# A change to a kernel

A Trainium2 kernel in raw Bass. Each change is traced through the code before it is run; then its result is given, and at the end why.

## The inputs

From the reference program:

~~~python
kernel_name = 'mk_audio_tower_d1_tok_audfeat256_r4_bad35e'
~~~

The reference program's inputs, by name, type and shape:

~~~text
x: float32 [64, 4, 256]
L0_tok_W1: float32 [64, 4]
L0_tok_b1: float32 [64]
L0_tok_W2: float32 [64, 64]
L0_tok_b2: float32 [64]
L0_tok_W3: float32 [64, 4]
L0_tok_b3: float32 [64]
L0_tok_W4: float32 [64, 64]
L0_tok_b4: float32 [64]
L0_attn_Wq: float32 [64, 64]
L0_attn_bq: float32 [64]
L0_attn_Wk: float32 [64, 64]
L0_attn_bk: float32 [64]
L0_attn_Wv: float32 [64, 64]
L0_attn_bv: float32 [64]
L0_attn_Wg: float32 [64, 192]
L0_attn_bg: float32 [192]
L0_attn_input_bias: float32 [64]
L0_attn_norm_scale: float32 [64]
L0_ffn_Wr: float32 [64, 8]
L0_ffn_br: float32 [8]
L0_ffn_W1: float32 [8, 64, 64]
L0_ffn_b1: float32 [8, 64]
L0_ffn_g1: float32 [8, 64]
L0_ffn_be1: float32 [8, 64]
L0_ffn_m1: float32 [8, 64]
L0_ffn_v1: float32 [8, 64]
L0_ffn_W2: float32 [8, 64, 64]
L0_ffn_b2: float32 [8, 64]
L0_ffn_g2: float32 [8, 64]
L0_ffn_be2: float32 [8, 64]
L0_ffn_m2: float32 [8, 64]
L0_ffn_v2: float32 [8, 64]
L0_ffn_Wo: float32 [8, 64, 64]
L0_ffn_bo: float32 [8, 64]
~~~

## The kernel

This version passes the check below. Parts that the changes do not touch are left out, as marked.

~~~python
from contextlib import ExitStack
import concourse.bass as bass
from concourse import mybir
F32 = mybir.dt.float32
ALU = mybir.AluOpType
ACT = mybir.ActivationFunctionType
AX_X = mybir.AxisListType.X
P = 128
D = 64
T = 256
NB = 64
GB = 8
SB = GB // 2
G = NB // GB
PC = SB * T
HC = PC // 2
# ... lines 17 to 23 stand in the diff
NFC = NB // 2 * T // FC
TOK_EPS, RMS_EPS, BN_EPS = 1e-5, 1e-8, 1e-3
# ... lines 26 to 32 stand in the diff
    with ExitStack() as ctx:
        def sb(name, shape):
            return ctx.enter_context(nc.sbuf_tensor(name, shape, F32))
        def sem(name):
            return ctx.enter_context(nc.semaphore(name))
        ident = sb("ident", [P, P])
        mean_mat = sb("mean_mat", [P, P])
# ... lines 40 to 60 left out
        decay_ends = sb("decay_ends", [P, G * GB])
        X = sb("X", [4, GB * T])
        A = sb("A", [P, GB * T])
        CT = sb("CT", [P, PC])
        Z = sb("Z", [P, GB * T])
        U = sb("U", [P, GB * UW])
        UF = sb("UF", [P, GB * UW])
        SQ = sb("SQ", [P, PC])
        XC_IS = sb("XC_IS", [P, PC])
        RS_FS = sb("RS_FS", [P, PC])
        LF_UT = sb("LF_UT", [P, PC])
        LI = sb("LI", [P, PC])
        K_NN = sb("K_NN", [P, PC])
# ... lines 74 to 76 left out
        EO = sb("EO", [P, PC])
        M = sb("M", [P, SB * UW])
        NC_ = sb("NC_", [P, PC])
        HR = sb("HR", [P, PC])
        AT = sb("AT", [P, GB, 3 * C])
        ends = sb("ends", [P, GB])
        lam = sb("lam", [P, GB])
        SQL = sb("SQL", [P, PC])
        RSL = sb("RSL", [P, PC])
        zeros = sb("zeros", [P, C])
        side = sb("side", [P, 2])
        rows = SQL[0:NV, 0:P]
        bn_rows = SQL[0:NBN, P:2 * P]
        w2_raw = RSL[:, 0:P]
        w4_raw = RSL[0:D, P:2 * P]
        H1 = [A[:, 0:1024].rearrange("p (s c) -> p s c", s=2), A[:, 1024:2048].rearrange("p (s c) -> p s c", s=2)]
        H2 = [Z[:, 0:1024].rearrange("p (s c) -> p s c", s=2), Z[:, 1024:2048].rearrange("p (s c) -> p s c", s=2)]
        WM = AT[:, 0:4, 0:T]
        BOW = LF_UT[:, 0:T]
        wb = K_NN[:, :].rearrange("p (t c) -> p t c", t=2)
# ... lines 97 to 103 left out
        TB = [ctx.enter_context(nc.psum_tensor(f"TB{j}", [P, 512], F32)) for j in range(4)]
        QB = [ctx.enter_context(nc.psum_tensor(f"QB{j}", [P, 512], F32)) for j in range(4)]
# ... lines 106 to 108 left out
        Z3 = Z[:, :].rearrange("p (n c) -> p n c", c=T)
# ... lines 110 to 113 left out
        def hs(h):
            return slice(HC * h, HC * h + HC)
# ... lines 116 to 119 left out
        def hh(a, h):
            return HH[:, bass.ds(a * PC + HC * h, HC)]
        def xn2(a, h):
            return XN2[:, bass.ds(a * PC + HC * h, HC)]
        def col(name):
            i = ROWS.index(name)
            return cols[:, i:i + 1]
        def bn_cols(name):
            i = NV + BN_ROWS.index(name) * EP
            return cols[:, i:i + EP]
        neg_bf, bias_i, neg_bo, a_bias, c_bias, out_scale = (col2[:, i:i + 1] for i in range(6))
# ... lines 131 to 148 left out
        s = {n: sem(n) for n in (
            "ac_mm", "a_out", "c_out", "mix_relu", "mix_mm", "mix_add", "uf_out", "fin_mm", "fin_add", "h1_out",
            "lnc_mm", "sq_out", "xc_out", "var_mm", "rs_ln", "rs_out", "xn_out",
            "proj_mm", "f_out", "i_out", "k_out", "q_out", "v_out", "o_out", "kz_out",
            "f_abs", "f_exp", "f_log", "lf_out", "li_out", "m_out", "t1_out", "lf2_out", "lg_out",
            "o_abs", "o_exp", "o_log", "sp_out", "ee_out", "et_out",
            "fs_out", "is_out", "nc_out", "ends_out", "nd_out", "ar_out", "eu_out", "u_out", "lam_in", "lam_out",
            "ends_kept", "ik_out", "nn_out", "nq_out", "den_mm", "den_sq", "den_out",
            "at_mm", "at_out", "ut_mm", "ut_out", "av_mm", "tmp_out", "hr_a", "hr_out", "o_h",
            "sqo_out", "rms_mm", "rms_add", "rr_ln", "rr_out", "y_out", "h2_out",
            "l2c_mm", "sq2_out", "xc2_out", "var2_mm", "rs2_ln", "rs2_out", "xn2_out", "feat_out")}
# ... lines 160 to 163 left out
        def after(engine, semaphore, count):
            if not isinstance(count, int) or count > 0:
                engine.wait_ge(semaphore, count)
# ... lines 167 to 169 left out
        def _(sp):
            def load_x(g):
                return sp.dma_start(X[:, :].rearrange("d (b l) -> d b l", l=T),
                                    x[bass.ds(g * GB, GB)].rearrange("b d l -> d b l"))
# ... lines 174 to 181 left out
            for n, v in (("tok_b1", tok_b1), ("tok_b2", tok_b2), ("tok_b3", tok_b3), ("tok_b4", tok_b4), ("bq", bq),
                         ("bk", bk), ("bv", bv), ("bgi", bg[0:D]), ("bgf", bg[D:2 * D]), ("bgo", bg[2 * D:3 * D]),
                         ("input_bias", input_bias), ("norm_scale", norm_scale)):
                i = ROWS.index(n)
# ... lines 186 to 188 left out
            with sp.Fori(1, G) as g:
                sp.wait_ge(s["ac_mm"], 4 * g)
                load_x(g).then_inc(x_in, 16)
            ov = out.rearrange("(g s f n) (p r) d -> g s f p n (r d)", g=G, s=2, f=2, n=2, r=2)
            with sp.Fori(0, G) as g:
# ... lines 194 to 198 left out
            for f in range(2):
                sp.wait_ge(stored[f], 16 * 2 * G)
        @block.gpsimd
        def _(pool):
# ... lines 203 to 223 left out
            for i, v in enumerate((b1, g1, be1, m1, v1, b2, g2, be2, m2, v2)):
# ... lines 225 to 238 left out
            def turn(it, att, late):
                a, l = it - 1, it - 2
                if late:
                    for h in range(2):
                        pool.wait_ge(s["rr_out"], 2 * l + h + 1)
                        nc.gpsimd.tensor_tensor(RSL[:, hs(h)], HR[:, hs(h)], RSL[:, hs(h)], ALU.mult)\
                            .then_inc(s["y_out"], 1)
                if att:
                    pool.wait_ge(s["k_out"], 2 * a + 2)
                    pool.wait_ge(s["at_mm"], GB * a)
                    for k in range(2):
                        nc.gpsimd.tensor_tensor(KZ[:, k, :], K_NN[:, :], side[:, k:k + 1].to_broadcast([P, PC]),
                                                ALU.mult).then_inc(s["kz_out"], 1)
                    pool.wait_ge(s["m_out"], SB * a + SB)
                    nc.gpsimd.tensor_tensor(rowsof(LF_UT[:, :]), rowsof(LF_UT[:, :]), M3[:, :, 0:T], ALU.add)\
                        .then_inc(s["t1_out"], 1)
                    pool.wait_ge(s["t1_out"], a + 1)
                    nc.gpsimd.tensor_tensor(rowsof(LF_UT[:, :]), rowsof(LF_UT[:, :]), M3[:, :, 1:UW], ALU.subtract)\
# ... lines 257 to 261 left out
                    nc.gpsimd.tensor_tensor(LI[:, :], LI[:, :], NC_[:, :], ALU.add).then_inc(s["ar_out"], 1)
                    nc.gpsimd.tensor_tensor(XC_IS[:, :], XC_IS[:, :], K_NN[:, :], ALU.mult).then_inc(s["ik_out"], 1)
                    for h in range(2):
                        pool.wait_ge(s["eu_out"], a + 1)
                        pool.wait_ge(s["v_out"], 2 * a + h + 1)
                        nc.gpsimd.tensor_tensor(V[:, hs(h)], V[:, hs(h)], LI[:, hs(h)], ALU.mult)\
                            .then_inc(s["u_out"], 1)
                    for h in range(2):
                        pool.wait_ge(s["nn_out"], SB * a + 2 * h + 2)
                        nc.gpsimd.tensor_tensor(K_NN[:, hs(h)], K_NN[:, hs(h)], Q[:, hs(h)], ALU.mult)\
                            .then_inc(s["nq_out"], 1)
                    pool.wait_ge(s["sp_out"], a + 1)
                    nc.gpsimd.tensor_tensor(EO[:, :], EO[:, :], NC_[:, :], ALU.add).then_inc(s["ee_out"], 1)
                if late:
                    for n in range(SB):
                        pool.wait_ge(s["xn2_out"], 2 * l + n // 2 + 1)
                        pool.wait_ge(s["feat_out"], SB * l + n)
                        nc.gpsimd.tensor_tensor(feat[:, :], feat[:, :], XN2[:, bass.ds(l * PC + T * n, T)], ALU.add)\
# ... lines 280 to 282 left out
            with pool.Fori(3, G + 1) as it:
                turn(it, True, True)
            turn(G + 1, False, True)
            pool.wait_ge(b["bo_out"], 1)
            def residual(g):
                for f in range(2):
                    after(pool, b["res"], 2 * g - 1 + f)
                    nc.gpsimd.tensor_tensor(rowsof(R1[f]), rowsof(hh(g, f)),
                                            BOW.unsqueeze(1).to_broadcast([P, 2, T]), ALU.add).then_inc(b["res_a"], 1)
            residual(0)
            with pool.Fori(1, G) as g:
                residual(g)
        @block.scalar
        def _(act):
            act.wait_ge(w_cleared, 2)
            for i, w in enumerate((Wg[:, D:2 * D], Wg[:, 0:D], Wk, Wq, Wv, Wg[:, 2 * D:3 * D])):
                for h in range(2):
                    act.dma_start(wproj[half[h], i, D * h:D * h + D], w).then_inc(att_loaded, 16)
            nc.scalar.preload_act_table_set(LN_EXP)
            act.wait_ge(derived, 6)
            def relu(it, k, js):
                for i, j in enumerate(js):
                    act.wait_ge(s["mix_add"], 28 * it + 4 * k + i + 1)
                    nc.scalar.activation(U3[:, 2 * j:2 * j + 2, 1:UW], Z3[:, 2 * j:2 * j + 2, :], ACT.Relu)\
                        .then_inc(s["mix_relu"], 1)
# ... lines 308 to 321 stand in the diff
                    for h in range(2):
                        act.wait_ge(s["o_h"], 2 * l + h + 1)
                        nc.scalar.activation(SQL[:, hs(h)], HR[:, hs(h)], ACT.Square).then_inc(s["sqo_out"], 1)
                if att:
                    for h in range(2):
# ... lines 327 to 353 stand in the diff
                        nc.scalar.activation(LF_UT[:, hs(h)], QB[2 + h][:, :], ACT.Identity, bias=neg_bf, scale=-1.0)\
                            .then_inc(s["f_out"], 1)
                    for h in range(2):
# ... lines 357 to 371 stand in the diff
                        nc.scalar.activation(V[:, hs(h)], QB[2 + h][:, :], ACT.Identity, bias=col("bv"))\
                            .then_inc(s["v_out"], 1)
                    for h in range(2):
# ... lines 375 to 400 stand in the diff
                    nc.scalar.activation(SQ[:, :], EO[:, :], ACT.Abs).then_inc(s["o_abs"], 1)
                    act.wait_ge(s["o_abs"], a + 1)
# ... lines 403 to 428 stand in the diff
                        nc.scalar.activation(UF3[half[1], 2 * j:2 * j + 2, 0:T - 1],
# ... lines 430 to 435 stand in the diff
                        nc.scalar.activation(SQ[:, C * n:C * n + C], QB[n][:, C:2 * C], ACT.Identity,
                                             scale=lam[:, 2 * n:2 * n + 1]).then_inc(s["tmp_out"], 1)
                if mix:
                    for h in range(2):
                        act.wait_ge(s["fin_add"], 2 * it + h + 1)
                        nc.scalar.activation(hh(it, h), Z[:, hs(h)], ACT.Relu, bias=c_bias).then_inc(s["h1_out"], 1)
# ... lines 442 to 444 left out
            with act.Fori(3, G) as it:
                turn(it, True, True, True)
            turn(G, False, True, True)
            turn(G + 1, False, False, True)
            act.wait_ge(setup_out, 4)
            for i, n in enumerate(("v1", "v2")):
                nc.scalar.activation(bn_s[:, i, :], bn_cols(n), ACT.Ln, bias=BN_EPS).then_inc(bn_ln, 1)
            act.wait_ge(bn_ln, 2)
            nc.scalar.activation(bn_s[:, :, :], bn_s[:, :, :], ACT.Exp, scale=-0.5).then_inc(bn_rs, 1)
            for t in range(2):
                act.wait_ge(b["nmx"], 1)
                nc.scalar.activation(wx[:, t, :], QB[t][:, 0:E], ACT.Exp, bias=wmx[:, t:t + 1],
                                     accum_out=wsm[:, t:t + 1]).then_inc(b["ex"], 1)
            act.wait_ge(bn_ready, 7)
            def h1(g, t):
                for k in range(2):
                    act.wait_ge(b["l1_mm"], 16 * g + 2 * t + k + 1)
                    nc.scalar.activation(H1[t % 2][:, k, :], TB[k][:, :], ACT.Relu, bias=bn_t[:, 0, t % EP:t % EP + 1],
                                         scale=bn_s[:, 0, t % EP:t % EP + 1]).then_inc(b["h1"], 1)
            def h2(g, t):
                for k in range(2):
                    act.wait_ge(b["l2_mm"], 16 * g + 2 * t + k + 1)
                    nc.scalar.activation(H2[t % 2][:, k, :], TB[2 + k][:, :], ACT.Relu,
                                         bias=bn_t[:, 1, t % EP:t % EP + 1],
                                         scale=bn_s[:, 1, t % EP:t % EP + 1]).then_inc(b["h2"], 1)
# ... lines 470 to 475 left out
            with act.Fori(1, G) as g:
                experts(g)
            h2(G - 1, 2 * EP - 1)
        @block.tensor
        def _(pe):
            pe.wait_ge(id_ready, 2)
            pe.wait_ge(mix_loaded, 16 * N_MIX)
            pe.transpose(TB[0][:, 0:P], w2_raw, ident[:, :]).then_inc(setup_mm, 1)
            pe.transpose(TB[1][:, 0:D], w4_raw, ident[0:D, 0:D]).then_inc(setup_mm, 1)
            pe.wait_ge(rows_loaded, 16 * NV)
            pe.transpose(TB[2][:, 0:NV], rows, ident[0:NV, 0:NV]).then_inc(setup_mm, 1)
            pe.wait_ge(bn_loaded, 16 * N_BN)
            pe.transpose(TB[3][:, 0:NBN], bn_rows, ident[0:NBN, 0:NBN]).then_inc(setup_mm, 1)
# ... lines 489 to 498 stand in the diff
                freed = (None, "rs_ln", "f_out", "i_out", "k_out", "q_out")[p]
                for h in range(2):
                    if p == 0:
                        pe.wait_ge(s["xn_out"], 2 * a + h + 1)
                        if late:
                            pe.wait_ge(s["rms_add"], 2 * l + h + 1)
                    else:
# ... lines 506 to 523 stand in the diff
            def turn(it, mix, att, late):
# ... lines 525 to 533 stand in the diff
                    pe.wait_ge(s["hr_out"], SB * a)
                    for h in range(2):
                        pe.wait_ge(s["h1_out"], 2 * a + h + 1)
# ... lines 537 to 545 stand in the diff
                            .then_inc(s["rms_mm"], 1)
                if att:
                    for h in range(2):
                        pe.wait_ge(s["xc_out"], 2 * a + h + 1)
                        pe.wait_ge(s["sq_out"], 2 * a + h + 1)
# ... lines 551 to 592 stand in the diff
                        pe.wait_ge(s["at_out"], GB * a + 6 + h + 1)
                        for c in range(4):
                            mm = pe.transpose(QB[h][:, C * c:C * c + C], V[:, HC * h + C * c:HC * h + C * c + C],
                                              ident[:, :])
# ... lines 597 to 607 stand in the diff
                        pe.wait_ge(s["ut_out"], 2 * a + n // 2 + 1)
                        if n < 2:
                            pe.wait_ge(s["ut_out"], 2 * a + n + 1)
                        else:
                            pe.wait_ge(s["den_sq"], 2 * a + n - 1)
                        for c, w in ((0, T), (1, C)):
                            for k in range(2):
                                mm = pe.matmul(QB[n][half[k], T * c:T * c + w],
                                               LF_UT[:, C * (2 * n + c) + D * k:C * (2 * n + c) + D * k + D],
                                               AT[:, SB * k + n, T * c:T * c + w], start=True, stop=True)
                        mm.then_inc(s["av_mm"], 1)
                if mix:
                    for h in range(2):
                        pe.wait_ge(s["uf_out"], 8 * it + 4 * h + 4)
                        for k in range(2):
                            n = SB * k + 2 * h
                            mm = pe.matmul(TB[h][half[k], :], w4T[:, :], UF3[:, n:n + 2, 0:T], start=True, stop=True)
                        mm.then_inc(s["fin_mm"], 1)
# ... lines 626 to 628 left out
            turn(1, True, True, False)
            turn(2, True, True, True)
            with pe.Fori(3, G) as it:
                turn(it, True, True, True)
            turn(G, False, True, True)
            turn(G + 1, False, False, True)
# ... lines 635 to 641 stand in the diff
                    .then_inc(b["lg_mm"], 1)
            for t in range(2):
                pe.wait_ge(b["wb"], t + 1)
                for p in range(EP):
                    mm = pe.matmul(TB[p][:, P * t:P * t + P], wb[:, t, P * p:P * p + P], ident[:, :],
                                   start=True, stop=True)
# ... lines 648 to 655 left out
            def l1(g, t):
                for k in range(2):
                    pe.wait_ge(b["h1"], 16 * g + 2 * t)
                    pe.matmul(TB[k][:, :], fw1[:, k, t % EP, :], xn2(g, t // EP), start=True, stop=True)\
                        .then_inc(b["l1_mm"], 1)
            def l2(g, t):
                for k in range(2):
                    pe.wait_ge(b["h1"], 16 * g + 2 * t + k + 1)
                    pe.wait_ge(b["h2"], 16 * g + 2 * t)
                    pe.matmul(TB[2 + k][:, :], fw2[:, t % EP, :], H1[t % 2][:, k, :], start=True, stop=True)\
                        .then_inc(b["l2_mm"], 1)
            def l3(g, t):
                f, p = t // EP % 2, t % EP
                if p == 0:
                    after(pe, b["res"], 2 * g - 1 + f)
# ... lines 671 to 676 left out
            def turn_out(g, f):
                pe.wait_ge(b["res"], 2 * g + f + 1)
                after(pe, b["tr_out"], 4 * g - 2 + 2 * f)
# ... lines 680 to 696 left out
            with pe.Fori(1, G) as g:
                experts(g)
            l2(G - 1, 2 * EP - 1)
            l3(G - 1, 2 * EP - 2)
            l3(G - 1, 2 * EP - 1)
            turn_out(G - 1, 1)
        @block.vector
        def _(dve):
# ... lines 705 to 707 left out
            for m, v in ((mean_mat, 1.0 / D), (sum_mat, 1.0)):
# ... lines 709 to 713 left out
            nc.vector.tensor_tensor(center_mat[:, :], ident[:, :], mean_mat[:, :], ALU.subtract).then_inc(mats, 1)
            for i, (dst, src) in enumerate(((w2T[:, :], TB[0][:, 0:P]), (w4T[:, :], TB[1][:, 0:D]),
                                            (cols[:, 0:NV], TB[2][:, 0:NV]), (cols[:, NV:NV + NBN], TB[3][:, 0:NBN]))):
# ... lines 717 to 719 left out
            nc.vector.tensor_scalar(neg_bf, col("bgf"), -1.0, None, ALU.mult).then_inc(derived, 1)
            nc.vector.tensor_scalar(bias_i, col("bgi"), col("input_bias"), 0.1, ALU.add, ALU.mult).then_inc(derived, 1)
            nc.vector.tensor_scalar(neg_bo, col("bgo"), -1.0, None, ALU.mult).then_inc(derived, 1)
            nc.vector.tensor_tensor(a_bias, col("tok_b1"), col("tok_b2"), ALU.add).then_inc(derived, 1)
            nc.vector.scalar_tensor_tensor(out=c_bias, in0=col("tok_b4"), scalar=2.0, in1=col("tok_b3"),
                                           op0=ALU.mult, op1=ALU.add).then_inc(derived, 1)
            nc.vector.tensor_scalar(out_scale, col("norm_scale"), RMS_SCALE ** 0.5, None, ALU.mult)\
# ... lines 727 to 729 left out
            def add(it, k, js):
                for i, j in enumerate(js):
                    dve.wait_ge(s["mix_mm"], 28 * it + 4 * k + i + 1)
                    nc.vector.tensor_tensor(Z[:, tc(j)], TB[j][:, :], A[:, tc(j)], ALU.add).then_inc(s["mix_add"], 1)
            def scores(a, bs):
                for bb in bs:
                    dve.wait_ge(s["at_mm"], GB * a + bb + 1)
                    nc.vector.tensor_tensor(AT[:, bb, :], QB[SCORE_BANK[bb]][:, 0:3 * C], causal[:, :], ALU.mult)\
                        .then_inc(s["at_out"], 1)
            def turn(it, mix, att, late):
# ... lines 740 to 747 stand in the diff
                    dve.wait_ge(s["nn_out"], SB * a)
                    for h in range(2):
# ... lines 750 to 756 stand in the diff
                        dve.wait_ge(s["den_out"], l + 1)
                        dve.wait_ge(s["rms_mm"], 2 * l + h + 1)
                        nc.vector.tensor_tensor(RSL[:, hs(h)], QB[2 + h][:, :], K_NN[:, hs(h)], ALU.add)\
                            .then_inc(s["rms_add"], 1)
                if att:
                    for h in range(2):
                        dve.wait_ge(s["xc_out"], 2 * a + h + 1)
                        dve.wait_ge(s["rs_out"], 2 * a + h + 1)
# ... lines 765 to 777 stand in the diff
                    for h in range(2):
                        dve.wait_ge(s["proj_mm"], 12 * a + 4 + h + 1)
                        nc.vector.tensor_scalar(K_NN[:, hs(h)], QB[2 + h][:, :], col("bk"), 1.0 / 8.0, ALU.add,
                                                ALU.mult).then_inc(s["k_out"], 1)
                    for h in range(2):
                        dve.wait_ge(s["proj_mm"], 12 * a + 6 + h + 1)
                        nc.vector.tensor_scalar(Q[:, hs(h)], QB[h][:, :], col("bq"), None, ALU.add)\
                            .then_inc(s["q_out"], 1)
                    dve.wait_ge(s["i_out"], 2 * a + 2)
                    nc.vector.tensor_scalar(LI[:, :], LI[:, :], 10.0, None, ALU.mult).then_inc(s["li_out"], 1)
                    dve.wait_ge(s["f_log"], a + 1)
                    nc.vector.scalar_tensor_tensor(out=LF_UT[:, :], in0=LF_UT[:, :], scalar=0.0, in1=SQ[:, :],
                                                   op0=ALU.min, op1=ALU.subtract).then_inc(s["lf_out"], 1)
                    dve.wait_ge(s["lf_out"], a + 1)
                    dve.wait_ge(s["li_out"], a + 1)
                    for n in range(SB):
# ... lines 794 to 809 stand in the diff
                                                     0.0, ALU.add, ALU.min).then_inc(s["nc_out"], 1)
                    dve.wait_ge(s["nc_out"], GB * a + GB)
                    dve.wait_ge(s["nd_out"], a)
                    dve.wait_ge(s["ends_kept"], a)
                    dve.wait_ge(s["lam_in"], 2 * a)
                    nc.vector.tensor_copy(ends[:, :].unsqueeze(2), NC3[:, :, C - 1:C]).then_inc(s["ends_out"], 1)
                    dve.wait_ge(s["ends_out"], a + 1)
                    nc.vector.scalar_tensor_tensor(out=NC3, in0=ends[:, :].unsqueeze(2).to_broadcast([P, GB, C]),
                                                   scalar=REF, in1=NC3, op0=ALU.mult, op1=ALU.subtract)\
                        .then_inc(s["nd_out"], 1)
                    nc.vector.tensor_scalar(lam[:, 0:GB:2], ends[:, 0:GB:2], 1.0 - REF, None, ALU.mult)\
                        .then_inc(s["lam_in"], 1)
# ... lines 822 to 837 stand in the diff
                    dve.wait_ge(s["fs_out"], a + 1)
                    dve.wait_ge(s["ik_out"], a + 1)
                    dve.wait_ge(s["kz_out"], 2 * a + 2)
                    for n in range(SB):
                        r = slice(T * n, T * n + T)
# ... lines 843 to 855 stand in the diff
                    for n in range(SB):
                        dve.wait_ge(s["tmp_out"], SB * a + n + 1)
                        nc.vector.scalar_tensor_tensor(out=HR3[:, n, C:T], in0=SQ[:, C * n:C * n + C],
# ... lines 859 to 875 stand in the diff
            with dve.Fori(3, G) as it:
                turn(it, True, True, True)
            turn(G, False, True, True)
            turn(G + 1, False, False, True)
            dve.wait_ge(bn_rs, 1)
            for i, (gn, bn, mn) in enumerate((("g1", "b1", "m1"), ("g2", "b2", "m2"))):
                nc.vector.tensor_tensor(bn_s[:, i, :], bn_s[:, i, :], bn_cols(gn), ALU.mult).then_inc(bn_ready, 1)
                nc.vector.tensor_tensor(bn_t[:, i, :], bn_cols(bn), bn_cols(mn), ALU.subtract).then_inc(bn_ready, 1)
            dve.wait_ge(bn_ready, 4)
            nc.vector.tensor_tensor(bn_t[:, :, :], bn_t[:, :, :], bn_s[:, :, :], ALU.mult).then_inc(bn_ready, 1)
            dve.wait_ge(bn_ready, 5)
            for i, ben in enumerate(("be1", "be2")):
                nc.vector.tensor_tensor(bn_t[:, i, :], bn_t[:, i, :], bn_cols(ben), ALU.add).then_inc(bn_ready, 1)
            dve.wait_ge(ffn_loaded, 16 * N_FFN)
            nc.vector.tensor_scalar(wr[:, :], wr[:, :], 1.0 / NB, None, ALU.mult).then_inc(bn_ready, 1)
# ... lines 891 to 894 left out
            nc.vector.tensor_scalar(wmx, wmx, -1.0, None, ALU.mult).then_inc(b["nmx"], 1)
# ... lines 896 to 898 left out
            for t in range(2):
                nc.vector.tensor_scalar(wn[:, t, :], wx[:, t, :], wrc[:, t:t + 1], None, ALU.mult)\
# ... lines 901 to 906 left out
            for p in range(EP):
                nc.vector.tensor_copy(WM[:, p, :], TB[p][:, 0:T]).then_inc(b["w_out"], 1)
# ... lines 909 to 912 left out
            def weigh(g, t):
                for k in range(2):
                    dve.wait_ge(b["h2"], 16 * g + 2 * t + k + 1)
                    v = rowsof(H2[t % 2][:, k, :])
                    nc.vector.tensor_tensor(v, v, WM[:, t % EP, :].unsqueeze(1).to_broadcast([P, 2, T]), ALU.mult)\
                        .then_inc(b["hw"], 1)
            def finish(g, f):
                dve.wait_ge(b["l3_mm"], 2 * g + f + 1)
                dve.wait_ge(b["res_a"], 2 * g + f + 1)
                after(dve, b["tr_mm"], 2 * g - 1 + f)
                nc.vector.tensor_tensor(RES[f], QB[f][:, :], R1[f], ALU.add).then_inc(b["res"], 1)
# ... lines 924 to 942 left out
            with dve.Fori(1, G) as g:
                experts(g)
            finish(G - 1, 1)
            token_major(G - 1, 1)
# ... lines 947 to 964 left out
~~~

## The check

Each version is built for the chip and then run in the instruction-level simulator with its race detector on. The run must end, and the outputs must be finite and agree with the reference within bounds. A version can fail by a data race, a semaphore race, a deadlock, NaN or inf, wrong values, a read of memory that it has not written, or a refusal by the build. The simulator fills memory that was never written with NaN and refuses most reads of bytes that still belong to an earlier tile.

## Change 1, to the kernel above

~~~diff
--- before.py
+++ after.py
@@ -17,7 +17,7 @@
 C = 128
 REF = 0.45
 E = 8
-LN_EXP = "natural_log_exp_and_others"
+LN_EXP, LN, EXP_TANH = "natural_log_exp_and_others", "natural_log", "exp_and_others"
 EP = E // 2
 UW = T + 1
 FC = 512
@@ -26,7 +26,9 @@
 ROWS = ["tok_b1", "tok_b2", "tok_b3", "tok_b4", "bq", "bk", "bv", "bgi", "bgf", "bgo", "input_bias", "norm_scale"]
 BN_ROWS = ["b1", "g1", "be1", "m1", "v1", "b2", "g2", "be2", "m2", "v2"]
 NV, NBN = len(ROWS), len(BN_ROWS) * EP
-SCORE_BANK = (0, 1, 2, 3, 2, 3, 0, 1)
+SCORE_BANK = (0, 1, 2, 3, 0, 1, 0, 1)
+JS = (2, 3, 0, 1)
+JS_LAST = (0, 2, 1, 3)
 RMS_SCALE = 2.0 ** 40
 def build(nc, x, tok_W1, tok_b1, tok_W2, tok_b2, tok_W3, tok_b3, tok_W4, tok_b4, Wq, bq, Wk, bk, Wv, bv,
           Wg, bg, input_bias, norm_scale, Wr, br, W1, b1, g1, be1, m1, v1, W2, b2, g2, be2, m2, v2, Wo, bo, out):
@@ -308,14 +310,14 @@
             def turn(it, mix, att, late):
                 a, l = it - 1, it - 2
                 if mix:
-                    for j in range(4):
-                        act.wait_ge(s["ac_mm"], 4 * it + j + 1)
+                    for i, j in enumerate(JS):
+                        act.wait_ge(s["ac_mm"], 4 * it + i + 1)
                         nc.scalar.activation(A3[half[0], 2 * j:2 * j + 2, :], rowsof(TB[j][half[0], :]), ACT.Identity,
                                              bias=a_bias[half[0], :]).then_inc(s["a_out"], 1)
                         nc.scalar.activation(A3[half[1], 2 * j:2 * j + 2, ::-1], rowsof(TB[j][half[0], :]),
                                              ACT.Identity, bias=a_bias[half[0], :]).then_inc(s["a_out"], 1)
-                    for j in range(4):
-                        act.wait_ge(s["a_out"], 8 * it + 2 * j + 2)
+                    for i, j in enumerate(JS):
+                        act.wait_ge(s["a_out"], 8 * it + 2 * i + 2)
                         nc.scalar.activation(U3[:, 2 * j:2 * j + 2, 1:UW], A3[:, 2 * j:2 * j + 2, :], ACT.Relu)\
                             .then_inc(s["mix_relu"], 1)
                 if late:
@@ -327,27 +329,31 @@
                         act.wait_ge(s["lnc_mm"], 2 * a + h + 1)
                         nc.scalar.activation(SQ[:, hs(h)], QB[h][:, :], ACT.Square).then_inc(s["sq_out"], 1)
                 if mix:
-                    relu(it, 0, range(4))
+                    relu(it, 0, JS)
+                nc.scalar.preload_act_table_set(LN)
                 if late:
                     for h in range(2):
                         act.wait_ge(s["rms_add"], 2 * l + h + 1)
                         nc.scalar.activation(RSL[:, hs(h)], RSL[:, hs(h)], ACT.Ln, scale=RMS_SCALE)\
                             .then_inc(s["rr_ln"], 1)
+                if att:
+                    for h in range(2):
+                        act.wait_ge(s["var_mm"], 2 * a + h + 1)
+                        nc.scalar.activation(RS_FS[:, hs(h)], QB[h][:, :], ACT.Ln, bias=TOK_EPS)\
+                            .then_inc(s["rs_ln"], 1)
+                nc.scalar.preload_act_table_set(EXP_TANH)
+                if att:
+                    for h in range(2):
+                        act.wait_ge(s["rs_ln"], 2 * a + h + 1)
+                        nc.scalar.activation(RS_FS[:, hs(h)], RS_FS[:, hs(h)], ACT.Exp, scale=-0.5)\
+                            .then_inc(s["rs_out"], 1)
+                if late:
                     for h in range(2):
                         act.wait_ge(s["rr_ln"], 2 * l + h + 1)
                         nc.scalar.activation(RSL[:, hs(h)], RSL[:, hs(h)], ACT.Exp, scale=-0.5)\
                             .then_inc(s["rr_out"], 1)
-                if att:
-                    for h in range(2):
-                        act.wait_ge(s["var_mm"], 2 * a + h + 1)
-                        nc.scalar.activation(RS_FS[:, hs(h)], QB[h][:, :], ACT.Ln, bias=TOK_EPS)\
-                            .then_inc(s["rs_ln"], 1)
-                    for h in range(2):
-                        act.wait_ge(s["rs_ln"], 2 * a + h + 1)
-                        nc.scalar.activation(RS_FS[:, hs(h)], RS_FS[:, hs(h)], ACT.Exp, scale=-0.5)\
-                            .then_inc(s["rs_out"], 1)
-                if mix:
-                    relu(it, 1, range(4))
+                if mix:
+                    relu(it, 1, JS)
                 if att:
                     for h in range(2):
                         act.wait_ge(s["proj_mm"], 12 * a + h + 1)
@@ -357,15 +363,15 @@
                         act.wait_ge(s["proj_mm"], 12 * a + 2 + h + 1)
                         nc.scalar.activation(LI[:, hs(h)], QB[h][:, :], ACT.Tanh, bias=bias_i, scale=0.1)\
                             .then_inc(s["i_out"], 1)
-                    nc.scalar.preload_act_table_set(LN_EXP)
                     act.wait_ge(s["f_out"], 2 * a + 2)
                     nc.scalar.activation(SQ[:, :], LF_UT[:, :], ACT.Abs).then_inc(s["f_abs"], 1)
                     act.wait_ge(s["f_abs"], a + 1)
                     nc.scalar.activation(SQ[:, :], SQ[:, :], ACT.Exp, scale=-1.0).then_inc(s["f_exp"], 1)
+                    nc.scalar.preload_act_table_set(LN_EXP)
                     act.wait_ge(s["f_exp"], a + 1)
                     nc.scalar.activation(SQ[:, :], SQ[:, :], ACT.Ln, bias=1.0).then_inc(s["f_log"], 1)
                 if mix:
-                    relu(it, 2, range(4))
+                    relu(it, 2, JS)
                 if att:
                     for h in range(2):
                         act.wait_ge(s["proj_mm"], 12 * a + 8 + h + 1)
@@ -375,26 +381,19 @@
                         act.wait_ge(s["proj_mm"], 12 * a + 10 + h + 1)
                         nc.scalar.activation(EO[:, hs(h)], QB[h][:, :], ACT.Identity, bias=neg_bo, scale=-1.0)\
                             .then_inc(s["o_out"], 1)
-                if late:
-                    for h in range(2):
-                        act.wait_ge(s["l2c_mm"], 2 * l + h + 1)
-                        nc.scalar.activation(SQL[:, hs(h)], QB[2 + h][:, :], ACT.Square).then_inc(s["sq2_out"], 1)
-                if mix:
-                    relu(it, 3, range(4))
+                if mix:
+                    relu(it, 3, JS)
                 if att:
                     act.wait_ge(s["lf2_out"], a + 1)
                     nc.scalar.activation(RS_FS[:, :], LF_UT[:, :], ACT.Exp).then_inc(s["fs_out"], 1)
                     act.wait_ge(s["lg_out"], a + 1)
                     nc.scalar.activation(XC_IS[:, :], LI[:, :], ACT.Exp).then_inc(s["is_out"], 1)
-                if late:
-                    for h in range(2):
-                        act.wait_ge(s["var2_mm"], 2 * l + h + 1)
-                        nc.scalar.activation(RSL[:, hs(h)], QB[h][:, :], ACT.Ln, bias=TOK_EPS)\
-                            .then_inc(s["rs2_ln"], 1)
-                    for h in range(2):
-                        act.wait_ge(s["rs2_ln"], 2 * l + h + 1)
-                        nc.scalar.activation(RSL[:, hs(h)], RSL[:, hs(h)], ACT.Exp, scale=-0.5)\
-                            .then_inc(s["rs2_out"], 1)
+                if mix:
+                    relu(it, 4, JS)
+                if late:
+                    for h in range(2):
+                        act.wait_ge(s["l2c_mm"], 2 * l + h + 1)
+                        nc.scalar.activation(SQL[:, hs(h)], QB[2 + h][:, :], ACT.Square).then_inc(s["sq2_out"], 1)
                 if att:
                     act.wait_ge(s["lf_out"], a + 1)
                     act.wait_ge(s["o_out"], 2 * a + 2)
@@ -403,26 +402,24 @@
                     nc.scalar.activation(SQ[:, :], SQ[:, :], ACT.Exp, scale=-1.0).then_inc(s["o_exp"], 1)
                     act.wait_ge(s["o_exp"], a + 1)
                     nc.scalar.activation(SQ[:, :], SQ[:, :], ACT.Ln, bias=1.0).then_inc(s["o_log"], 1)
-                if mix:
-                    relu(it, 4, range(4))
                 if att:
                     act.wait_ge(s["ar_out"], a + 1)
                     nc.scalar.activation(LI[:, :], LI[:, :], ACT.Exp).then_inc(s["eu_out"], 1)
                     act.wait_ge(s["lam_in"], 2 * a + 2)
                     nc.scalar.activation(lam[:, :], lam[:, :], ACT.Exp).then_inc(s["lam_out"], 1)
                 if mix:
-                    relu(it, 5, range(4))
-                if att:
-                    for h in range(2):
-                        act.wait_ge(s["ut_mm"], 2 * a + h + 1)
-                        nc.scalar.activation(LF_UT[:, hs(h)], QB[h][:, :], ACT.Identity).then_inc(s["ut_out"], 1)
-                    for h in range(2):
-                        act.wait_ge(s["den_mm"], 2 * a + h + 1)
-                        nc.scalar.activation(K_NN[:, hs(h)], QB[2 + h][:, :], ACT.Square).then_inc(s["den_sq"], 1)
-                    act.wait_ge(s["ee_out"], a + 1)
-                    nc.scalar.activation(EO[:, :], EO[:, :], ACT.Exp, scale=-1.0).then_inc(s["et_out"], 1)
-                if mix:
-                    for i, j in enumerate((0, 2, 1, 3)):
+                    relu(it, 5, JS)
+                if late:
+                    for h in range(2):
+                        act.wait_ge(s["var2_mm"], 2 * l + h + 1)
+                        nc.scalar.activation(RSL[:, hs(h)], QB[h][:, :], ACT.Ln, bias=TOK_EPS)\
+                            .then_inc(s["rs2_ln"], 1)
+                    for h in range(2):
+                        act.wait_ge(s["rs2_ln"], 2 * l + h + 1)
+                        nc.scalar.activation(RSL[:, hs(h)], RSL[:, hs(h)], ACT.Exp, scale=-0.5)\
+                            .then_inc(s["rs2_out"], 1)
+                if mix:
+                    for i, j in enumerate(JS_LAST):
                         act.wait_ge(s["mix_add"], 28 * it + 24 + i + 1)
                         nc.scalar.activation(UF3[half[0], 2 * j:2 * j + 2, 1:T], Z3[half[0], 2 * j:2 * j + 2, 0:T - 1],
                                              ACT.Relu).then_inc(s["uf_out"], 1)
@@ -430,6 +427,14 @@
                                              Z3[half[1], 2 * j:2 * j + 2, T - 2::-1],
                                              ACT.Relu).then_inc(s["uf_out"], 1)
                 if att:
+                    for h in range(2):
+                        act.wait_ge(s["ut_mm"], 2 * a + h + 1)
+                        nc.scalar.activation(LF_UT[:, hs(h)], QB[h][:, :], ACT.Identity).then_inc(s["ut_out"], 1)
+                    for h in range(2):
+                        act.wait_ge(s["den_mm"], 2 * a + h + 1)
+                        nc.scalar.activation(K_NN[:, hs(h)], QB[2 + h][:, :], ACT.Square).then_inc(s["den_sq"], 1)
+                    act.wait_ge(s["ee_out"], a + 1)
+                    nc.scalar.activation(EO[:, :], EO[:, :], ACT.Exp, scale=-1.0).then_inc(s["et_out"], 1)
                     act.wait_ge(s["lam_out"], a + 1)
                     for n in range(SB):
                         act.wait_ge(s["av_mm"], SB * a + n + 1)
@@ -489,10 +494,10 @@
             pe.wait_ge(setup_out, 4)
             pe.wait_ge(cleared, 6)
             def layer(it, k, js):
-                for i, j in enumerate(js):
-                    pe.wait_ge(s["mix_relu"], 28 * it + 4 * k + j + 1)
+                for j in js:
+                    pe.wait_ge(s["mix_relu"], 28 * it + 4 * k + JS.index(j) + 1)
                     if k == 0:
-                        pe.wait_ge(s["c_out"], 4 * it + j + 1)
+                        pe.wait_ge(s["c_out"], 4 * it + JS.index(j) + 1)
                     pe.matmul(TB[j][:, :], w2T[:, :], U3[:, 2 * j:2 * j + 2, 0:T], start=True, stop=True)\
                         .then_inc(s["mix_mm"], 1)
             def project(a, l, p, late):
@@ -506,18 +511,18 @@
                         pe.wait_ge(s[freed], 2 * a + h + 1)
                     pe.matmul(QB[2 - 2 * (p % 2) + h][:, :], wproj[:, p, :], XC_IS[:, hs(h)], start=True, stop=True)\
                         .then_inc(s["proj_mm"], 1)
-            def scores(a, l, bs, late):
+            def scores(a, bs):
                 for bb in bs:
                     k, n = bb // SB, bb % SB
                     bank = QB[SCORE_BANK[bb]]
                     if bb < 2:
                         pe.wait_ge(s["o_out"], 2 * a + bb + 1)
                     elif bb < 4:
-                        pe.wait_ge(s["xc2_out"], 2 * l + bb - 1) if late else pe.wait_ge(s["v_out"], 2 * a + bb - 1)
+                        pe.wait_ge(s["v_out"], 2 * a + bb - 1)
                     elif bb < 6:
+                        pe.wait_ge(s["at_out"], GB * a + bb - 3)
+                    else:
                         pe.wait_ge(s["at_out"], GB * a + bb - 1)
-                    else:
-                        pe.wait_ge(s["rs2_ln"], 2 * l + bb - 5) if late else pe.wait_ge(s["at_out"], GB * a + bb - 5)
                     pe.matmul(bank[:, 0:T], KZ[:, k, T * n:T * n + C], Q[:, T * n:T * n + T], start=True, stop=True)
                     pe.matmul(bank[:, T:T + C], KZ[:, k, T * n + C:T * n + T], Q[:, T * n + C:T * n + T],
                               start=True, stop=True).then_inc(s["at_mm"], 1)
@@ -525,9 +530,10 @@
                 a, l = it - 1, it - 2
                 if mix:
                     pe.wait_ge(x_in, 16 * it + 16)
-                    pe.wait_ge(s["fin_add"], 2 * it)
-                    pe.wait_ge(s["mix_add"], 28 * it)
-                    for j in range(4):
+                    after(pe, s["mix_add"], 28 * it)
+                    for j in JS:
+                        if j < 2:
+                            after(pe, s["fin_add"], 2 * it - 1 + j)
                         pe.matmul(TB[j][:, :], wac[:, :], X[:, tc(j)], start=True, stop=True)\
                             .then_inc(s["ac_mm"], 1)
                 if att:
@@ -537,9 +543,8 @@
                         pe.matmul(QB[h][:, :], center_mat[:, :], hh(a, h), start=True, stop=True)\
                             .then_inc(s["lnc_mm"], 1)
                 if mix:
-                    layer(it, 0, range(4))
-                if late:
-                    pe.wait_ge(s["hr_out"], SB * l + SB)
+                    layer(it, 0, JS)
+                if late:
                     for h in range(2):
                         pe.wait_ge(s["sqo_out"], 2 * l + h + 1)
                         pe.matmul(QB[2 + h][:, :], mean_mat[:, :], SQL[:, hs(h)], start=True, stop=True)\
@@ -551,42 +556,46 @@
                         pe.matmul(QB[h][:, :], mean_mat[:, :], SQ[:, hs(h)], start=True, stop=True)\
                             .then_inc(s["var_mm"], 1)
                 if mix:
-                    layer(it, 1, range(4))
+                    layer(it, 1, JS)
                 if att:
                     for p in range(4):
                         project(a, l, p, late)
                 if mix:
-                    layer(it, 2, range(4))
+                    layer(it, 2, JS)
                 if att:
                     for p in range(4, 6):
                         project(a, l, p, late)
+                if mix:
+                    layer(it, 3, JS)
+                if att:
+                    pe.wait_ge(s["kz_out"], 2 * a + 2)
+                    pe.wait_ge(s["q_out"], 2 * a + 2)
+                    scores(a, range(0, 4))
+                if mix:
+                    layer(it, 4, JS)
                 if late:
                     for h in range(2):
                         if att:
-                            pe.wait_ge(s["v_out"], 2 * a + h + 1)
+                            pe.wait_ge(s["at_out"], GB * a + 3 + h)
                         else:
                             pe.wait_ge(s["rms_add"], 2 * l + h + 1)
                         pe.wait_ge(s["h2_out"], 2 * l + h + 1)
                         pe.matmul(QB[2 + h][:, :], center_mat[:, :], hh(l, h), start=True, stop=True)\
                             .then_inc(s["l2c_mm"], 1)
                 if att:
-                    pe.wait_ge(s["kz_out"], 2 * a + 2)
-                    pe.wait_ge(s["q_out"], 2 * a + 2)
-                    scores(a, l, range(0, 4), late)
-                if mix:
-                    layer(it, 3, range(4))
-                if late:
-                    for h in range(2):
-                        if att:
-                            pe.wait_ge(s["at_out"], GB * a + h + 1)
+                    scores(a, range(4, 6))
+                if mix:
+                    layer(it, 5, JS)
+                if att:
+                    scores(a, range(6, 8))
+                if late:
+                    for h in range(2):
                         pe.wait_ge(s["sq2_out"], 2 * l + h + 1)
-                        pe.matmul(QB[h][:, :], mean_mat[:, :], SQL[:, hs(h)], start=True, stop=True)\
+                        pe.wait_ge(s["xc2_out"], 2 * l + h + 1)
+                        pe.matmul(QB[2 + h][:, :], mean_mat[:, :], SQL[:, hs(h)], start=True, stop=True)\
                             .then_inc(s["var2_mm"], 1)
-                if att:
-                    scores(a, l, range(4, 8), late)
-                if mix:
-                    layer(it, 4, range(4))
-                    layer(it, 5, range(4))
+                if mix:
+                    layer(it, 6, JS_LAST)
                 if att:
                     for h in range(2):
                         pe.wait_ge(s["u_out"], 2 * a + h + 1)
@@ -597,11 +606,10 @@
                         mm.then_inc(s["ut_mm"], 1)
                     for h in range(2):
                         pe.wait_ge(s["nq_out"], 2 * a + h + 1)
-                        pe.wait_ge(s["at_out"], GB * a + 4 + h + 1)
+                        if late:
+                            pe.wait_ge(s["rs2_ln"], 2 * l + h + 1)
                         pe.matmul(QB[2 + h][:, :], sum_mat[:, :], K_NN[:, hs(h)], start=True, stop=True)\
                             .then_inc(s["den_mm"], 1)
-                if mix:
-                    layer(it, 6, (0, 2, 1, 3))
                 if att:
                     pe.wait_ge(s["at_out"], GB * a + GB)
                     for n in range(SB):
@@ -635,7 +643,6 @@
             pe.wait_ge(ffn_loaded, 16 * N_FFN)
             pe.wait_ge(s["feat_out"], SB * G)
             pe.wait_ge(bn_ready, 8)
-            pe.wait_ge(s["rs2_ln"], 2 * G)
             for t in range(2):
                 pe.matmul(QB[t][:, 0:E], feat[:, P * t:P * t + P], wr[:, :], start=True, stop=False)
                 pe.matmul(QB[t][:, 0:E], ones_row[:, :], br_row[:, :], start=False, stop=True)\
@@ -740,8 +747,8 @@
                 a, l = it - 1, it - 2
                 if mix:
                     dve.wait_ge(s["fin_add"], 2 * it)
-                    for j in range(4):
-                        dve.wait_ge(s["ac_mm"], 4 * it + j + 1)
+                    for i, j in enumerate(JS):
+                        dve.wait_ge(s["ac_mm"], 4 * it + i + 1)
                         nc.vector.tensor_copy(CT[half[j // 2], 512 * (j % 2):512 * (j % 2) + 512], TB[j][half[1], :])\
                             .then_inc(s["c_out"], 1)
                 if att:
@@ -750,7 +757,7 @@
                         dve.wait_ge(s["sq_out"], 2 * a + h + 1)
                         nc.vector.tensor_copy(XC_IS[:, hs(h)], QB[h][:, :]).then_inc(s["xc_out"], 1)
                 if mix:
-                    add(it, 0, range(4))
+                    add(it, 0, JS)
                 if late:
                     dve.wait_ge(s["xn2_out"], 2 * l)
                     for h in range(2):
@@ -765,13 +772,7 @@
                         nc.vector.tensor_tensor(XC_IS[:, hs(h)], XC_IS[:, hs(h)], RS_FS[:, hs(h)], ALU.mult)\
                             .then_inc(s["xn_out"], 1)
                 if mix:
-                    add(it, 1, range(4))
-                if late:
-                    for h in range(2):
-                        dve.wait_ge(s["y_out"], 2 * l + h + 1)
-                        nc.vector.scalar_tensor_tensor(out=hh(l, h), in0=RSL[:, hs(h)], scalar=out_scale,
-                                                       in1=hh(l, h), op0=ALU.mult, op1=ALU.add)\
-                            .then_inc(s["h2_out"], 1)
+                    add(it, 1, JS)
                 if att:
                     if late:
                         dve.wait_ge(s["rms_add"], 2 * l + 2)
@@ -794,16 +795,17 @@
                         nc.vector.tensor_tensor_scan(M3[:, n, 1:UW], LF_UT[:, T * n:T * n + T], LI[:, T * n:T * n + T],
                                                      0.0, ALU.add, ALU.max).then_inc(s["m_out"], 1)
                 if mix:
-                    add(it, 2, range(4))
-                if late:
-                    for h in range(2):
-                        dve.wait_ge(s["sq2_out"], 2 * l + h + 1)
-                        nc.vector.tensor_copy(xn2(l, h), QB[2 + h][:, :]).then_inc(s["xc2_out"], 1)
+                    add(it, 2, JS)
+                if late:
+                    for h in range(2):
+                        dve.wait_ge(s["y_out"], 2 * l + h + 1)
+                        nc.vector.scalar_tensor_tensor(out=hh(l, h), in0=RSL[:, hs(h)], scalar=out_scale,
+                                                       in1=hh(l, h), op0=ALU.mult, op1=ALU.add)\
+                            .then_inc(s["h2_out"], 1)
+                if mix:
+                    add(it, 3, JS)
                 if att:
                     scores(a, range(0, 4))
-                if mix:
-                    add(it, 3, range(4))
-                if att:
                     dve.wait_ge(s["lf2_out"], a + 1)
                     for c in range(GB):
                         nc.vector.tensor_tensor_scan(NC_[:, C * c:C * c + C], LF_UT[:, C * c:C * c + C], zeros[:, :],
@@ -822,16 +824,14 @@
                     nc.vector.tensor_scalar(lam[:, 1:GB:2], ends[:, 1:GB:2], REF, None, ALU.mult)\
                         .then_inc(s["lam_in"], 1)
                     nc.vector.tensor_copy(decay_ends[:, bass.ds(a * GB, GB)], ends[:, :]).then_inc(s["ends_kept"], 1)
-                    scores(a, range(4, 8))
-                if late:
-                    for h in range(2):
-                        dve.wait_ge(s["xc2_out"], 2 * l + h + 1)
-                        dve.wait_ge(s["rs2_out"], 2 * l + h + 1)
-                        nc.vector.tensor_tensor(xn2(l, h), xn2(l, h), RSL[:, hs(h)], ALU.mult)\
-                            .then_inc(s["xn2_out"], 1)
-                if mix:
-                    add(it, 4, range(4))
-                if att:
+                if mix:
+                    add(it, 4, JS)
+                if late:
+                    for h in range(2):
+                        dve.wait_ge(s["sq2_out"], 2 * l + h + 1)
+                        nc.vector.tensor_copy(xn2(l, h), QB[2 + h][:, :]).then_inc(s["xc2_out"], 1)
+                if att:
+                    scores(a, range(4, 6))
                     dve.wait_ge(s["o_log"], a + 1)
                     nc.vector.scalar_tensor_tensor(out=EO[:, :], in0=EO[:, :], scalar=0.0, in1=SQ[:, :],
                                                    op0=ALU.max, op1=ALU.add).then_inc(s["sp_out"], 1)
@@ -843,13 +843,21 @@
                         nc.vector.tensor_tensor_scan(K_NN[:, r], RS_FS[:, r], XC_IS[:, r], 0.0, ALU.mult, ALU.add)\
                             .then_inc(s["nn_out"], 1)
                 if mix:
-                    add(it, 5, range(4))
+                    add(it, 5, JS)
+                if att:
+                    scores(a, range(6, 8))
+                if mix:
+                    add(it, 6, JS_LAST)
+                if late:
+                    for h in range(2):
+                        dve.wait_ge(s["xc2_out"], 2 * l + h + 1)
+                        dve.wait_ge(s["rs2_out"], 2 * l + h + 1)
+                        nc.vector.tensor_tensor(xn2(l, h), xn2(l, h), RSL[:, hs(h)], ALU.mult)\
+                            .then_inc(s["xn2_out"], 1)
                 if att:
                     dve.wait_ge(s["den_sq"], 2 * a + 2)
                     nc.vector.tensor_scalar(K_NN[:, :], K_NN[:, :], 1e-12, RMS_EPS, ALU.max, ALU.mult)\
                         .then_inc(s["den_out"], 1)
-                if mix:
-                    add(it, 6, (0, 2, 1, 3))
                 if att:
                     if late:
                         dve.wait_ge(s["y_out"], 2 * l + 2)
@@ -859,17 +867,18 @@
                                                        scalar=lam[:, 2 * n + 1:2 * n + 2], in1=QB[n][:, T:T + C],
                                                        op0=ALU.mult, op1=ALU.add).then_inc(s["hr_a"], 1)
                         nc.vector.tensor_copy(HR3[:, n, 0:C], QB[n][:, 0:C]).then_inc(s["hr_out"], 1)
+                if mix:
+                    for h in range(2):
+                        dve.wait_ge(s["fin_mm"], 2 * it + h + 1)
+                        nc.vector.tensor_tensor(Z[:, hs(h)], TB[h][:, :], CT[:, hs(h)], ALU.add)\
+                            .then_inc(s["fin_add"], 1)
+                if att:
                     dve.wait_ge(s["et_out"], a + 1)
                     for h in range(2):
                         dve.wait_ge(s["hr_out"], SB * a + 2 * h + 2)
                         dve.wait_ge(s["hr_a"], SB * a + 2 * h + 2)
                         nc.vector.tensor_tensor(HR[:, hs(h)], HR[:, hs(h)], EO[:, hs(h)], ALU.mult)\
                             .then_inc(s["o_h"], 1)
-                if mix:
-                    for h in range(2):
-                        dve.wait_ge(s["fin_mm"], 2 * it + h + 1)
-                        nc.vector.tensor_tensor(Z[:, hs(h)], TB[h][:, :], CT[:, hs(h)], ALU.add)\
-                            .then_inc(s["fin_add"], 1)
             turn(0, True, False, False)
             turn(1, True, True, False)
             turn(2, True, True, True)
~~~

### Trace

1. The diff, in order.
 - Constants: LN and EXP_TANH set names, SCORE_BANK becomes (0,1,2,3,0,1,0,1), and JS=(2,3,0,1) and JS_LAST=(0,2,1,3) are added.
 - ACT: mixer chunks run in JS order. The `rr_ln` and `rs_ln` Ln come before the `rs_out` and `rr_out` Exp, with preloads.
 - PE: `layer` waits by JS.index. The score waits are new, and so is the per-bank wait before ac_mm. The hr_out wait before rms_mm is gone. l2c_mm goes after layer 4. var2_mm moves from QB[h] to QB[2+h]. den_mm waits rs2_ln instead of at_out. Layer 6 goes before ut_mm. The final rs2_ln wait is gone.
 - DVE: JS order, h2_out after add 2, xc2_out after add 4, scores split 4/2/2, xn2_out after add 6, and fin_add ahead of o_h.

2. Mixer counts. ac_mm is issued for j=2,3,0,1. ACT and DVE both wait `4 * it + i + 1` with j from the same tuple, so count 4it+1 means TB[2] on all engines. a_out is two per chunk, and `8 * it + 2 * i + 2` matches. Layer 0 of j=0 waits mix_relu 28it+3 and c_out 4it+3, which are the third entries. Relus per turn are 4+6*4=28. Layer 6 in JS_LAST order waits JS.index(0)+1=3 for j=0 and 1 for j=2, matching relu 5 in JS order. add 6 and uf_out both use JS_LAST, as mix_mm does. fin_mm h=0 reads UF rows 0,1,4,5, which are j=0 and 2, the first four uf_out. Counts agree.

3. TB reuse at the turn edge. TB[2] and TB[3] need only `mix_add 28*it`. TB[0] needs the first fin_add of the previous turn, 2(it-1)+1 = 2it-1, and TB[1] needs 2it; the code waits `2 * it - 1 + j`. At it=0 the values are -1 and 0 and `after` skips them. ACT reads partitions half[0] of TB[j] and DVE reads half[1], so different quadrants of one bank. CT is protected by the kept DVE wait `fin_add 2*it`. Closed.

4. QB[0], QB[1] through a steady turn: lnc, var (waits xc_out, sq_out), p=1 (rs_ln), p=3 (i_out), p=5 (q_out waited by p=5's freed entry), scores 0,1 (o_out), scores 4,5 (`at_out GB*a + bb - 3` = +1,+2), scores 6,7 (`GB*a + bb - 1` = +5,+6, the reads of scores 4,5), ut_mm (at_out +7,+8), av. Each wait names the last reader of that bank.

5. QB[2], QB[3]: rms, p=0 (rms_add), p=2 (f_out), p=4 (k_out), scores 2,3 (v_out 2a+1, 2a+2), l2c (`at_out GB*a + 3 + h`, exactly scores 2 and 3), var2 (sq2_out and xc2_out, both readers), den (rs2_ln), av (den_sq). In turn 1, with no late part, does den_mm overwrite scores 2,3 unread? The at_out +5 wait before score 6 is earlier on PE and covers them. ACT Square and DVE copy of the l2c bank do not overlap, since DVE waits sq2_out.

6. Does rms_mm lose its guard? The removed count SB*l+SB equals SB*a. With att, the lnc_mm waits still hold hr_out SB*a. In turn G+1 there is no att. rms_mm h=0 waits sqo_out, which waits o_h 2l+1, whose explicit waits cover only n=0,1, while QB[2] is read by n=2. However o_h(0) follows all eight hr_a/hr_out instructions on DVE, whose queue the Trainium skill gives as strict FIFO. It also states that the DVE's next op starts only after the pipeline empties, with stale visibility as the exception for reads after writes; here only an earlier read matters. tmp_out's reader was waited by hr_a. Is such ordering accepted by the detector? In the earlier text, turn G+1's rms_mm(0) has hr_out 4G but no explicit wait for hr_a(2), which reads QB[2][T:T+C]; it leaned on DVE order too. Closed, with a small residue.

7. fin_add before o_h. Earlier, h1_out carried the hr_a waits; now it does not. The next lnc_mm writes QB[0], QB[1] after hr_out SB*a. hr_a(n) precedes hr_out(n) on DVE, so the same ordering closes it. ACT's next Square into SQ waits lnc_mm, hence hr_out, which follows hr_a(3)'s read of SQ. The next o_out writes EO; ACT has waited o_h 2l+2 in its late part, which is the previous turn's o_h. HR rewriting waits y_out 2l+2, which implies rr_out, hence rms_mm and sqo_out.

8. RSL and SQL. rms_add writes RSL after xn2_out 2l. rs2_ln overwrites RSL[h] after var2, which follows l2c, which waits h2_out, the last reader. SQL: sq2_out follows l2c_mm, issued on PE after rms_mm; the next sqo_out comes after ACT has waited var2_mm. K_NN: den_out follows den_sq, and rms_add waits den_out l+1. XN2: feat waits xn2_out.

9. Is there a cycle of waits?
 - relu 1 waits add 1, behind xn_out, needing rs_out, now ahead of relu 1.
 - relu 2 waits add 2, behind lf_out and the m scans, needing f_log, already issued.
 - add 3 is behind h2_out, needing y_out from Pool and rr_out from ACT, both earlier.
 - Scores 0-3 need o_out and kz_out, before relu 3. Layer 4 needs relu 3, which needs add 3 and so layer 3.
 - relu 4 needs add 4, behind the NC_ scans needing lf2_out; then sq2 needs l2c, after layer 4 and at_out +4.
 - xc2 needs sq2. Scores 4,5 on DVE follow. sp_out needs o_log, after sq2 on ACT. nn_out needs ik_out, which Pool issues before its eu_out wait.
 - Layer 5 needs relu 4. relu 5 needs add 5. Scores 6,7 and var2 come before layer 6. rs2_ln needs var2, before uf_out. add 6 needs layer 6, needing relu 5.
 - ut_mm needs u_out and eu_out, issued before relu 5. den_sq follows uf_out. av, tmp, hr, fin_add and o_h follow in line, et_out needing ee_out and sp_out.
 No cycle.

10. Short turns. Turn 0 runs mixer only. Turn G has `att` with late, and the mixer-free order keeps the same waits. In turn G+1, l2c waits rms_add and var2 its two readers. The final router writes QB[0], QB[1]; var2 no longer uses them, and feat_out 4G implies xn2_out, hence rs2_out and rs2_ln.

11. Tables. Relu, Identity and Square run under each set. Tanh runs under exp_and_others, which the Trainium skill lists with tanh. In turn G+1, rs2_ln's Ln comes with EXP_TANH preloaded, since the LN_EXP preload is inside `if att`. The skill says a compiler pass puts a load before each activation needing one, so this costs time only. Whether "natural_log" is a set name the builder knows is not in the skill's partial list; it remains a residue.

12. Weighing. Every bank's new writer names its predecessor's reader. The riskiest new access is rms_mm in turn G+1 with no hr_out wait, closed by o_h standing behind every hr_out on DVE. Next come the reliance of lnc_mm on DVE order for hr_a, and the set name. The forecast is that the version passes.

Verdict before the run: it passes the check (chance of passing: 85 in 100).

### Result

The version failed with a data race.

~~~text
PsumBankConflict: PSUM bank conflict (core 0): Activation READ(QB0) and the earlier DVE READ(QB0) both use PSUM bank 4, partitions 0-31, and nothing orders them: the earlier instruction is DVE instruction #215 and engine Activation is only synchronized with DVE instructions through #214.
Prior Instruction I-3134 : DVE TensorTensor wait:S[at_mm]>=15 out=[dt.float32@AT_set+2304:[[3072, 128], [1, 384]]] in=[dt.float32@QB0_set:[[512, 128], [1, 384]], dt.float32@causal_set:[[384, 128], [1, 384]]] op=AluOpType.mult  update:S[at_out]++1
Current Instruction I-788 : ACT Activation wait:S[var2_mm]>=1 out=[dt.float32@RSL_set:[[1024, 128], [1, 512]]] in=[dt.float32@QB0_set:[[512, 128], [1, 512]], 0.00001, 1, 0] func=ActivationFunctionType.Ln  update:S[rs2_ln]++1
~~~

## Trying a fix

Activation waits for `var2_mm` 1 and reads QB0 for `rs2_ln`. The DVE instruction, waiting for `at_mm` 15 (8 + 6 + 1), is score 6 of turn 2, which reads QB0 and makes `at_out` 15. PE issues score 6 and then var2; before the latter it waits only for `sq2_out` and `xc2_out`, so `var2_mm` says nothing of DVE #215. The change moved the var2 product to `QB[2 + h]`, but its reader, the Ln, still names `QB[h]`: it collides with the score read and takes scores for variances. Steps 5 and 10 moved only the product. The repair must make the reader follow its bank. Moving the product back would undo the change and break the `rs2_ln` wait before den_mm. The other printed readers match their banks.

~~~diff
--- before.py
+++ after.py
@@ -413,5 +413,5 @@
                     for h in range(2):
                         act.wait_ge(s["var2_mm"], 2 * l + h + 1)
-                        nc.scalar.activation(RSL[:, hs(h)], QB[h][:, :], ACT.Ln, bias=TOK_EPS)\
+                        nc.scalar.activation(RSL[:, hs(h)], QB[2 + h][:, :], ACT.Ln, bias=TOK_EPS)\
                             .then_inc(s["rs2_ln"], 1)
                     for h in range(2):
~~~

The Ln now reads the bank that `var2_mm` announces. DVE's copy out of that bank is ordered before it, because PE waits for `xc2_out` before var2, and den_mm already waits for `rs2_ln` before overwriting it. No count changes. Left over is a fault that the first one hid, most likely in turn G+1, where `rms_mm` leans on DVE order, or in the left-out lines; that weighs less than the evident mismatch. Chance of passing: 88 in 100.

The patched version passed the check.

The run confirms that reading `QB[2 + h]` ends the conflict and lets the check pass; the patched version was not run on a chip. The patch cures the fault and gives up nothing of the change. One reason in the try is false: moving the product back would not "break the `rs2_ln` wait before den_mm", which would still hold but no longer guard den_mm's own bank, while ut_mm, overwriting `QB[h]`, would lack that wait.

## Why change 1 failed

The rule, from the message and the Trainium skill's PSUM page, is that two engines may not touch one bank and quadrant unordered, reads included. Before the change, PE waited for `rs2_ln` before it wrote scores 6 and 7 over the variance. A chip would be harmed too: on any timing the Ln of the wrong contents enters RSL and `xn2`, and the page reports errors and wrong data for overlapping reads.

The trace in hindsight. Step 1 recorded only the PE side: "var2_mm moves from QB[h] to QB[2+h]". Step 5 then wrote "den (rs2_ln)" as if the Ln read QB[2] and QB[3]. It assumed that the consumer had followed the producer. The moved ACT block was printed in the diff and could be set beside the PE line.

Step 4 listed the users of QB[0] and QB[1] without this ACT read, so its "Each wait names the last reader of that bank" was false: ut_mm waits for `at_out` and not for that Ln. Step 8 followed the write into RSL and not its source. Step 10's "var2 no longer uses them" is true of PE alone: the Ln of turn G+1 still read those banks. Step 12's "Every bank's new writer names its predecessor's reader" was false for ut_mm in the same way, and it did not ask whether each reader names the bank that was written.

The residues of steps 6, 7 and 11 (DVE order for `hr_a` and `hr_out`, the "natural_log" set) are also in the patched version, which passed the check. Step 6 also gave the rule that the next DVE op waits for an empty pipeline too broadly: the VectorE page adds that a next op that is not held starts earlier.

To carry over. When a change moves a matmul's output to another PSUM bank, find every instruction that reads that output and compare the bank in its operand with the new one. A reader need not wait on the matmul's own semaphore: the copy that makes `xc2_out` reads the l2c product and waits on `sq2_out`. A correct semaphore count does not show that the reader reads what was written.
